# A change to a kernel

A Trainium2 kernel in raw Bass. Each change is traced through the code before it is run; then its result is given, and at the end why.

## The inputs

From the reference program:

~~~python
kernel_name = 'mk_xattn_ffn_d1_seqx_r4_a0ad05'
~~~

The reference program's inputs, by name, type and shape:

~~~text
x: float32 [4, 1024, 256]
ctx_1024: float32 [4, 77, 256]
L0_xattn_Wq: float32 [256, 256]
L0_xattn_Wkv: float32 [256, 512]
L0_xattn_Wout: float32 [256, 256]
L0_xattn_bout: float32 [256]
L0_ffn_w_fc: float32 [1024, 256]
L0_ffn_b_fc: float32 [1024]
L0_ffn_w_proj: float32 [256, 1024]
L0_ffn_b_proj: float32 [256]
~~~

## The kernel

This version passes the check below. Parts that the changes do not touch are left out, as marked.

~~~python
from contextlib import ExitStack
import concourse.bass as bass
from concourse import mybir
F32 = mybir.dt.float32
BF16 = mybir.dt.bfloat16
U32 = mybir.dt.uint32
I32 = mybir.dt.int32
ACT = mybir.ActivationFunctionType
ALU = mybir.AluOpType
AXX = mybir.AxisListType.X
P = 128
B, N, D = 4, 1024, 256
CTX = 77
HEADS, DH = 16, 16
HID = 4 * D
# ... lines 16 to 18 left out
TT = N // P
KT = -(-(CTX + N) // P)
KEYS = KT * P
KD = D // P
KH = HID // P
GH = 4
GROUPS = HEADS // GH
CHUNK = 512
CHUNKS = N // CHUNK
SUB = CHUNK // P
# ... lines 29 to 31 left out
GUARD = SLOTS * DH
ROWS = GUARD + 3
# ... lines 34 to 38 left out
VW = DH + 1
def chunk_steps():
    steps = []
    for c in range(CHUNKS):
        segs = []
        for t in range(KT):
            first = max(c * CHUNK, P * t - CTX) if t else c * CHUNK
            if first < (c + 1) * CHUNK:
                segs.append((t, first, (c + 1) * CHUNK - first))
        while segs:
            t, first, n = segs.pop(0)
            step = [(t, first, n, 0)]
            for s in segs:
                if n + s[2] <= CHUNK and n < CHUNK:
                    step.append((*s, n))
                    segs.remove(s)
                    break
            steps.append((c, step))
    return steps
# ... lines 58 to 78 stand in the diff
        for d, item in ((2, ("hamax", 2 * p)), (3, ("hq", 2 * p)), (4, ("hamax", 2 * p + 1)), (5, ("hq", 2 * p + 1)),
# ... lines 80 to 91 stand in the diff
        at[14 + 2 * t].append(("v", t))
# ... lines 93 to 100 stand in the diff
            at[12 + 16 * i + 2 * n].append(("wT", 4 * i + n))
    for g in range(GROUPS):
        for c in range(CHUNKS):
            s = NS * g + CHUNK_LAST[c] + 2
# ... lines 105 to 123 stand in the diff
    for s in SECTIONS:
        items = [it for k in range(SLOT_N) for it in slot_items(s, k) if it[0] in IN_BANK]
        used = [0] * NBANK
        for n, it in enumerate(items):
            where[s, it] = (n % NBANK, used[n % NBANK])
            used[n % NBANK] += 1
        base[s], step[s] = list(total), used
        total = [a + REPEAT.get(s, 1) * u for a, u in zip(total, used)]
    return where, base, step
BANK_AT, BANK_BASE, BANK_STEP = bank_counts()
class Where:
    def __init__(self, section, att=None, it=0):
        self.section, self.it = section, it
# ... lines 137 to 142 stand in the diff
            self.section == "pro" and used == 0
def build(nc, x, ctx_in, Wq, Wkv, Wout, bout, w_fc, b_fc, w_proj, b_proj, out):
    with ExitStack() as ctx:
        def sb(name, shape, dt=F32):
            return ctx.enter_context(nc.sbuf_tensor(name, shape, dt))
        def sem(name):
            return ctx.enter_context(nc.semaphore(name))
        ident = sb("ident", [P, P])
        ident_b = sb("ident_b", [P, P], BF16)
        mask = sb("mask", [P, P], BF16)
# ... lines 153 to 157 left out
        wq = sb("wq", [P, KD, D])
        wk = sb("wk", [P, KD, D])
        wv = sb("wv", [P, KD, D])
# ... lines 161 to 163 left out
        x_in = sb("x_in", [P, TT, D])
        ctx_rows = sb("ctx_rows", [CTX, D])
# ... lines 166 to 169 left out
        q_stack = sb("q_stack", [P, 2, GH, N], BF16)
# ... lines 171 to 173 left out
        probs = sb("probs", [P, 2, GH, CHUNK])
        o_rows = sb("o_rows", [P, 2, CHUNK])
        o_rec = sb("o_rec", [P, SUB * GH])
        att = sb("att", [P, TT, D])
        attT = sb("attT", [P, 2, KD, P])
# ... lines 179 to 182 left out
        xqT = sb("xqT", [P, 2, KD, P], BF16)
        hid = sb("hid", [P, 2, HID])
        hq = sb("hq", [P, 2, HID], BF16)
        hT = sb("hT", [P, 2, KH, P], BF16)
# ... lines 187 to 190 left out
        squares = sb("squares", [P, 2, CHUNK], BF16)
# ... lines 192 to 195 left out
        over = sb("over", [2 * GH, KD], BF16)
# ... lines 197 to 202 left out
        var = sb("var", [P, SUB])
        rs = sb("rs", [P, SUB])
        rt = sb("rt", [P, SUB])
        amax = sb("amax", [P, 2048 // BLK])
        magic = sb("magic", [P, 2048 // BLK])
        psS = ctx.enter_context(nc.psum_tensor("psS", [P, 4, CHUNK], F32))
# ... lines 209 to 214 stand in the diff
        presets = sem("presets")
# ... lines 216 to 228 stand in the diff
        dve_o = sem("dve_o")
        dve_g = sem("dve_g")
        xn_ready = sem("xn_ready")
        pool_mid = sem("pool_mid")
        parts_ready = sem("parts_ready")
        v_copied = sem("v_copied")
        stacked = [sem("stacked0"), sem("stacked1")]
        lead_ready = sem("lead_ready")
        mid_ready = sem("mid_ready")
        squared = sem("squared")
# ... lines 239 to 242 left out
        fcw_loaded = sem("fcw_loaded")
        biases_loaded = sem("biases_loaded")
        bfc_loaded = sem("bfc_loaded")
        guard_scored = sem("guard_scored")
        guard_read = sem("guard_read")
# ... lines 248 to 253 stand in the diff
        o_copied = sem("o_copied")
        att_ready = sem("att_ready")
        x1_ready = sem("x1_ready")
        x1_read = sem("x1_read")
        x1_biased = sem("x1_biased")
# ... lines 259 to 264 stand in the diff
        bfc_rest = x_res[0:3, SUB:TT, :].rearrange("p a b -> p (a b)")
        bias_parts = [xq[0:3, :, :].rearrange("p a b -> p (a b)")] + \
            [hT[0:3, i, :, :].rearrange("p a b -> p (a b)") for i in range(2)]
        block = ctx.enter_context(nc.Block())
        def taken(w, item):
            n, used, _ = w.bank(item)
            return bank_free[n], used + 1
        def read_flag(eng, b):
            eng.wait_ge(flag_ready, b + 1)
            eng.sem_inc(flag_seen, 1)
            return eng.value_load(flag_i[0:1, 0:1], min_val=0, max_val=2 * GH) > 0
        def sections(eng, emit):
# ... lines 277 to 280 left out
            emit(Where("last", B - 1))
            emit(Where("epi"))
        @block.sync
        def _(sp):
            def load(dst, src, s):
# ... lines 286 to 297 stand in the diff
                load(wo[:, :, :], Wout.rearrange("(k p) n -> p k n", p=P), biases_loaded)
                load(bout_all[:, :], bout.rearrange("(a d) -> a d", a=1).to_broadcast([P, D]), biases_loaded)
                load(bproj_all[:, :], b_proj.rearrange("(a d) -> a d", a=1).to_broadcast([P, D]), biases_loaded)
            def stack(b, g):
                buf, hf, lo = g % 2, g // 2, 64 * (g % 2)
                sp.wait_ge(parts_ready, b * UNITS + 5 * (hf + 1))
                if not (isinstance(b, int) and b == 0 and g < 2):
                    sp.wait_ge(pair_scored, (b * GROUPS + g - 1) * 2 * NS)
                for s in range(SLOTS):
                    sp.dma_start(q_stack[DH * s:DH * (s + 1), buf, :, :],
                                 q_parts[lo:lo + 64, hf, Q_PART[s], :]).then_inc(stacked[buf], 16)
                    sp.dma_start(k_stack[DH * s:DH * (s + 1), buf, :, :],
                                 k_parts[lo:lo + 64, hf, K_PART[s], :]).then_inc(stacked[buf], 16)
            def place_guard(b, g, guarded):
                with sp.If(guarded):
                    sp.wait_ge(guard_split, (b * GROUPS + g + 1) * 4)
# ... lines 314 to 316 left out
                with sp.Else():
                    sp.sem_inc(guard_placed, 48)
            def emit(w):
                a = w.att
                stages = SECTIONS[w.section]
                if "att" in stages:
                    guarded = read_flag(sp, a)
                    place_guard(a, 0, guarded)
                    if "prep" in stages:
# ... lines 326 to 332 stand in the diff
                        late_loads()
                for k in range(SLOT_N):
                    if "att" in stages and k % NS == NS - 1 and k // NS < GROUPS - 1:
                        place_guard(a, k // NS + 1, guarded)
                    if "att" in stages and k in (NS, 2 * NS):
# ... lines 338 to 340 left out
                    for item in slot_items(w.section, k):
# ... lines 342 to 354 left out
                        if kind == "proj":
                            sp.wait_ge(*taken(w, item))
# ... lines 357 to 361 left out
            for s in y_stored:
                sp.wait_ge(s, 16 * (B * TT // 4 + 1))
        @block.gpsimd
        def _(pool):
            pool.memset(ident[:, :], 0.0).then_inc(pool_mid, 1)
            pool.memset(mask[:, :], 0.0).then_inc(pool_mid, 1)
            pool.wait_ge(pool_mid, 2)
            pool.affine_select(out=ident[:, :], in_=ident[:, :], compare_op=ALU.not_equal, fill=1.0, base=0,
                               pattern=[[-1, P]], channel_multiplier=1).then_inc(pool_mid, 1)
            pool.affine_select(out=mask[:, :], in_=mask[:, :], compare_op=ALU.is_ge, fill=HIDDEN_SCORE, base=0,
                               pattern=[[1, P]], channel_multiplier=-1).then_inc(consts, 1)
            pool.memset(zero[:, :], 0.0).then_inc(consts, 1)
            pool.wait_ge(pool_mid, 3)
            pool.tensor_copy(ident_b[:, :], ident[:, :]).then_inc(consts, 1)
            pool.wait_ge(consts, 3)
            pool.memset(v_aug[:, :, :, DH:VW], 1.0).then_inc(pool_set, 1)
            pool.wait_ge(pool_set, 1)
            pool.memset(k_stack[GUARD:ROWS, :, :, :], 1.0).then_inc(pool_set, 1)
            pool.wait_ge(pool_set, 2)
            pool.memset(q_stack[GUARD:ROWS, :, :, :].bitcast(F32), 0.0).then_inc(pool_set, 1)
# ... lines 382 to 387 stand in the diff
                            pool.wait_ge(biases_loaded, 16 * 3)
                            for t in range(TT):
# ... lines 390 to 405 stand in the diff
                                pool.wait_ge(pv_done, w.att * SLOT_N + NS * (n + 1))
                            pool.tensor_tensor(v_aug[:, :, GH * n:GH * (n + 1), 0:DH],
                                               v_new[:, :, DH * GH * n:DH * GH * (n + 1)]
                                               .rearrange("p t (h d) -> p t h d", d=DH),
# ... lines 410 to 423 stand in the diff
                def exp(k, pair):
                    act.wait_ge(pair_scored, a * 2 * SLOT_N + 2 * k + pair + 1)
                    if k >= 2 or not isinstance(a, int) or a > 0:
                        act.wait_ge(pv_done, a * SLOT_N + k - 1)
                    n = sum(s[2] for s in STEPS[k % NS][1])
                    act.activation(probs[:, k % 2, 2 * pair:2 * pair + 2, 0:n], psS[:, 2 * pair:2 * pair + 2, 0:n],
                                   ACT.Exp, scale=DH ** -0.5).then_inc(probs_ready, 1)
                def copy_o(b, gc):
                    act.wait_ge(pv_done, b * SLOT_N + NS * (gc // CHUNKS) + CHUNK_LAST[gc % CHUNKS] + 1)
                    if gc >= 2 or not isinstance(b, int) or b > 0:
                        act.wait_ge(att_ready, b * GROUPS * CHUNKS + gc - 1)
                    act.copy(o_rows[:, gc % 2, :], psO[:, :]).then_inc(o_copied, 1)
                def read_out(item):
                    kind, t = item
                    n, used, _ = w.bank(item)
# ... lines 439 to 441 left out
                    if kind == "ctxT":
                        last = act.copy(xcT[:, :, 0:CTX], halves[:, :, 0:CTX])
                    if kind == "xnT":
                        last = act.copy(xcT[:, :, CTX + P * t:CTX + P * (t + 1)], halves)
                    if kind == "v":
                        if t == 0 and w.section != "pro":
# ... lines 448 to 454 stand in the diff
                        if t >= 2:
                            act.wait_ge(*taken(w, ("proj", t - 2)))
                        last = act.copy(hT[:, t % 2, :, :].rearrange("p k n -> p (k n)"), ps[:, :].bitcast(BF16))
# ... lines 458 to 464 stand in the diff
                        for s in stacked:
                            act.wait_ge(s, 16 * 2 * SLOTS * (2 * a + hf + 1))
                    act.wait_ge(bank_full[n], used + 1)
                    act.copy(parts[:, hf, 0, lo:hi], psD[n][:, 0:hi - lo]).then_inc(lead_ready, 1)
                    act.wait_ge(*taken(w, item))
                    act.copy(parts[:, hf, 1, lo:hi], rest[:, t % 2, 0:hi - lo]).then_inc(mid_ready, 1)
                if "att" in stages:
                    if w.section == "first":
                        act.wait_ge(presets, 2)
                    exp(0, 0)
                    exp(0, 1)
                if "ffn" in stages:
                    copy_o(w.ffn, GROUPS * CHUNKS - 1)
                for k in range(SLOT_N):
                    attends = "att" in stages and k + 1 < SLOT_N
# ... lines 480 to 485 stand in the diff
                            leading_parts(item)
                        if item[0] == "fc":
                            t, half = item[1] // 2, item[1] % 2
                            n, used, _ = w.bank(item)
                            act.wait_ge(bank_full[n], used + 1)
                            if t >= 2:
                                act.wait_ge(hq_ready, TT * w.ffn + t - 1)
# ... lines 493 to 500 left out
        def _(dve):
            def chain(s, ins, count):
                ins.then_inc(s, 1)
                dve.wait_ge(s, count)
            def layer_norm(src, dst, s, c0):
                for t in range(SUB):
                    last = dve.bn_stats(stats[:, t, :], src[:, t, :])
# ... lines 508 to 527 left out
                for t in range(SUB):
                    last = dve.tensor_scalar(dst[:, t, :], src[:, t, :], mean[:, t:t + 1], rs[:, t:t + 1],
# ... lines 530 to 543 left out
                return dve.tensor_tensor(q.rearrange("p (a k) -> p a k", k=BLK), vb, mb, ALU.subtract)
            def quantise(v, q, n, s, c0):
                exponents(v, n, s, c0)
                return round_off(v, q, n, s, c0)
            dve.memset(xcT[:, :, CTX + N:KEYS], 0.0)
            dve.memset(ones3[:, :], 1.0)
# ... lines 550 to 565 stand in the diff
                                  ident[:, :].rearrange("p (g d h) -> p g h d", g=2, d=DH), AXX,
                                  ALU.add).then_inc(presets, 1)
            def emit(w):
                a = w.att
                stages = SECTIONS[w.section]
                def guard(g):
                    G = a * GROUPS + g
                    with dve.If(guarded):
                        for j in range(GH):
                            for qt in range(TT):
                                dve.wait_ge(guard_scored, G * GH * TT + j * TT + qt + 1)
# ... lines 577 to 587 left out
                    with dve.Else():
                        dve.sem_inc(guard_read, GH * TT)
                        dve.sem_inc(guard_split, 4)
                def handle(item):
                    kind, t = item
                    if kind in IN_BANK and kind not in BY_ACT and kind != "fc":
                        n, used, _ = w.bank(item)
                        ps = psD[n]
                        dve.wait_ge(bank_full[n], used + 1)
                        def evac(ins, ready=None):
                            ins.then_inc(bank_free[n], 1)
                            if ready is not None:
# ... lines 600 to 611 stand in the diff
                        dve.wait_ge(lead_ready, w.prep * UNITS + t + 1)
# ... lines 613 to 619 stand in the diff
                        c0 = 4 * w.prep
                        dve.wait_ge(*taken(w, ("norm", UNITS - 1)))
                        dve.tensor_reduce(norm_q[:, :], norms[:, :, 0:2], AXX, ALU.max)
                        chain(dve_b, dve.tensor_reduce(norm_k[:, :], norms[:, :, 2:5], AXX, ALU.max), c0 + 1)
                        chain(dve_b, dve.tensor_tensor(norm_q[:, :], norm_q[:, :], norm_k[:, :], ALU.mult), c0 + 2)
                        dve.tensor_scalar(over[:, :], norm_q[:, :], SAFE_SQ, None, ALU.is_gt).then_inc(over_ready, 1)
                    if kind == "flag":
                        c0 = 4 * w.prep + 2
                        chain(dve_b, dve.tensor_reduce(flag_new[:, :], ps[0:1, 0:KD], AXX, ALU.max), c0 + 1)
                        chain(dve_b, dve.tensor_tensor(flag_f[:, :], flag_f[:, :], flag_new[:, :], ALU.max), c0 + 2)
                        dve.sem_inc(bank_free[n], 1)
# ... lines 631 to 649 left out
                    if kind in ("oT", "oTl"):
                        b, t = (a, t) if kind == "oT" else (w.ffn, GROUPS * CHUNKS - 1)
                        g, c = t // CHUNKS, t % CHUNKS
                        rows = ps[:, :].rearrange("p (a b) -> p a b", b=32)
                        dve.reciprocal(o_rec[:, :], rows[:, :, DH]).then_inc(dve_o, 1)
                        dve.wait_ge(dve_o, b * GROUPS * CHUNKS + t + 1)
                        rec = o_rec[:, :].rearrange("p (s j) -> p s j", s=SUB)
                        dst = att[:, SUB * c:SUB * (c + 1), 64 * g:64 * (g + 1)]
                        evac(dve.tensor_tensor(dst.rearrange("p s (j d) -> p s j d", d=DH),
# ... lines 659 to 674 stand in the diff
                        evac(dve.tensor_copy(xqT[:, t % 2, :, :].rearrange("p k n -> p (k n)"),
                                             ps[:, 0:P].bitcast(BF16)))
                    if kind == "hamax":
                        dve.wait_ge(*taken(w, ("fc", 2 * t)))
                        dve.wait_ge(*taken(w, ("fc", 2 * t + 1)))
                        exponents(hid[:, t % 2, :], HID, dve_hq, 4 * (TT * w.ffn + t))
                    if kind == "hq":
                        round_off(hid[:, t % 2, :], hq[:, t % 2, :], HID, dve_hq,
                                  4 * (TT * w.ffn + t)).then_inc(hq_ready, 1)
                    if kind == "proj":
                        dve.wait_ge(x1_biased, 2 * w.ffn + t // SUB + 1)
                        dve.wait_ge(y_stored[t % 4], 16 * (TT // 4 * w.ffn + t // 4 + 1))
# ... lines 687 to 689 left out
                    guard(0)
                for k in range(SLOT_N):
                    if "att" in stages and k % NS == NS - 1 and k // NS < GROUPS - 1:
                        guard(k // NS + 1)
                    for item in slot_items(w.section, k):
                        handle(item)
# ... lines 696 to 705 stand in the diff
                def handle(item):
                    kind, t = item
                    if kind not in IN_BANK:
                        return
                    n, used, fresh = w.bank(item)
                    ps = psD[n]
                    if not fresh:
                        pe.wait_ge(bank_free[n], used)
                    if kind == "ctxT":
                        pe.wait_ge(ctx_loaded, 16 * (w.prep + 1))
                        for kk in range(KD):
                            last = pe.transpose(ps[:, kk * P:kk * P + CTX], ctx_rows[:, kk * P:(kk + 1) * P],
                                                ident[0:CTX, 0:CTX])
                    if kind == "xnT":
                        pe.wait_ge(xn_ready, 2 * w.prep + t // SUB + 1)
# ... lines 721 to 740 stand in the diff
                    if kind == "flag":
                        pe.wait_ge(over_ready, w.prep + 1)
                        last = pe.matmul(ps[:, 0:KD], ones8[:, :], over[:, :], start=True, stop=True)
                    if kind == "wT":
                        i = t % 4
                        pe.wait_ge(w_taken, t // 4 + 1)
                        for kk in range(2):
                            for h in range(2):
                                src = (2 * i + h) * D + kk * P if t < 4 else h * HID + (2 * i + kk) * P
                                last = pe.transpose(ps[:, 64 * (2 * kk + h):64 * (2 * kk + h + 1)].bitcast(BF16),
                                                    w_quant[:, src:src + P], ident_b[:, :])
                    if kind in ("oT", "oTl"):
                        b, t = (a, t) if kind == "oT" else (w.ffn, GROUPS * CHUNKS - 1)
                        pe.wait_ge(o_copied, b * GROUPS * CHUNKS + t + 1)
                        for s in range(SUB):
                            last = pe.transpose(ps[:, s * P:(s + 1) * P], o_rows[:, t % 2, s * P:(s + 1) * P],
# ... lines 757 to 766 stand in the diff
                                             start=(kk == 0), stop=(kk == KD - 1))
                    if kind == "xqT":
                        pe.wait_ge(xq_ready, 2 * w.ffn + t // SUB + 1)
                        for kk in range(KD):
                            last = pe.transpose(ps[:, kk * P // 2:(kk + 1) * P // 2].bitcast(BF16),
                                                xq[:, t % SUB, kk * P:(kk + 1) * P], ident_b[:, :])
                    if kind == "fc":
                        tt, half = t // 2, t % 2
                        cols = slice(512 * half, 512 * (half + 1))
                        pe.wait_ge(*taken(w, ("xqT", tt)))
                        if w.section == "loop" and item == ("fc", 0):
                            pe.wait_ge(bfc_placed, 48)
                        pe.matmul(ps[:, :], ones3[:, :], bfc3[:, cols], start=True, stop=False)
                        for kk in range(KD):
                            last = pe.matmul(ps[:, :], xqT[:, tt % 2, kk, :], wfc[:, kk, cols],
                                             start=False, stop=(kk == KD - 1))
                    if kind == "hT":
                        pe.wait_ge(hq_ready, TT * w.ffn + t + 1)
                        for kk in range(KH):
                            last = pe.transpose(ps[:, kk * P // 2:(kk + 1) * P // 2].bitcast(BF16),
                                                hq[:, t % 2, kk * P:(kk + 1) * P], ident_b[:, :])
                    if kind == "proj":
                        pe.wait_ge(*taken(w, ("hT", t)))
                        for kk in range(KH):
                            last = pe.matmul(ps[:, 0:D], hT[:, t % 2, kk, :], wproj[:, kk, :],
                                             start=(kk == 0), stop=(kk == KH - 1))
                    last.then_inc(bank_full[n], 1)
                def guard(g):
# ... lines 795 to 797 left out
                    with pe.If(guarded):
                        if g or w.section != "first":
                            pe.wait_ge(probs_ready, a * 2 * SLOT_N + 2 * NS * g)
                        for j in range(GH):
                            for qt in range(TT):
                                if j or qt:
                                    pe.wait_ge(guard_read, G * GH * TT + j * TT + qt)
                                keys = CTX + P * (qt + 1)
                                for bank in range(-(-keys // 512)):
                                    lo, hi = 512 * bank, min(512 * (bank + 1), keys)
                                    m0 = max(lo, keys - P)
                                    last = pe.matmul(psS[:, bank, 0:hi - lo],
                                                     q_stack[0:GUARD, buf, j, P * qt:P * (qt + 1)],
                                                     k_stack[0:GUARD, buf, j, lo:hi], start=True, stop=(m0 >= hi))
                                    if m0 < hi:
                                        last = pe.matmul(psS[:, bank, m0 - lo:hi - lo], mask[:, :],
                                                         ident_b[:, m0 - keys + P:hi - keys + P],
                                                         start=False, stop=True)
                                last.then_inc(guard_scored, 1)
                        pe.wait_ge(guard_read, (G + 1) * GH * TT)
                        for qt in range(TT):
                            last = pe.transpose(psS[0:GH, 2 + qt // 4, P * (qt % 4):P * (qt % 4 + 1)],
                                                neg_max[:, qt, :], ident[:, :])
                        last.then_inc(guard_T, 1)
                        pe.wait_ge(guard_placed, 48 * (G + 1))
                    with pe.Else():
                        pe.sem_inc(guard_scored, GH * TT)
                        pe.sem_inc(guard_T, 1)
                def pv(k):
# ... lines 827 to 833 stand in the diff
                        gc = CHUNKS * g + c
                        if gc or w.section != "first":
                            pe.wait_ge(o_copied, a * GROUPS * CHUNKS + gc)
                    for s, (t, first, n, off) in enumerate(segs):
                        for j in range(GH):
                            h = GH * g + j
                            last = pe.matmul(psO[32 * j:32 * j + VW, first - c * CHUNK:first - c * CHUNK + n],
# ... lines 841 to 844 left out
                    last.then_inc(pv_done, 1)
                def score_pair(k, pair):
                    g, (c, segs) = k // NS, STEPS[k % NS]
                    buf = g % 2
                    if k:
# ... lines 850 to 865 stand in the diff
                for k in range(SLOT_N):
                    if "att" in stages and k + 1 < SLOT_N:
                        if (k + 1) % NS == 0:
                            guard((k + 1) // NS)
                        score_pair(k + 1, 0)
# ... lines 871 to 880 left out
def kernel(**inputs):
# ... lines 882 to 887 left out
    for name in _INS:
        a = _np.ascontiguousarray(inputs[name])
        arrays[f"in_{name}_dram"] = a
        args.append(nc.dram_tensor(f"in_{name}_dram", a.shape, _mybir.dt.from_np(a.dtype), kind="ExternalInput").ap())
    shape, dtype = _OUT
    args.append(nc.dram_tensor("out_0_dram", shape, _mybir.dt.from_np(_np.dtype(dtype)), kind="ExternalOutput").ap())
# ... lines 894 to 896 left out
~~~

## The check

Each version is built for the chip and then run in the instruction-level simulator with its race detector on. The run must end, and the outputs must be finite and agree with the reference within bounds. A version can fail by a data race, a semaphore race, a deadlock, NaN or inf, wrong values, a read of memory that it has not written, or a refusal by the build. The simulator fills memory that was never written with NaN and refuses most reads of bytes that still belong to an earlier tile. The race detector takes semaphore waits and drains, with what follows from them, as order. Queue order serves between TensorE's matmuls and transposes, except in the row-tile case below; on another engine it does not order a compute instruction's write after an earlier compute instruction's read, whatever the distance. It also counts as data races, when nothing orders them, two engines on one PSUM bank and 32-partition quadrant, reads included; two matmuls from different row tiles of one tiling mode into one bank and quadrant; and two Pool instructions in which different Q7 cores both read or both write the same 16 partitions, the cores being counted from each operand's start partition. A wait on an engine's compute instruction covers its earlier compute instructions. Most reads of SBUF or PSUM bytes last written under another tensor's name are refused, padding included.

## Change 1, to the kernel above

~~~diff
--- before.py
+++ after.py
@@ -58,21 +58,23 @@
 STEPS = chunk_steps()
 NS = len(STEPS)
 SLOT_N = GROUPS * NS
+def diagonal(seg):
+    t, first, n, _ = seg
+    return max(min(P * t - CTX + P, first + n) - first, 0)
+CUT_STEPS = [sum(any(diagonal(s) for s in segs) for _, segs in STEPS[:i]) for i in range(NS + 1)]
 CHUNK_LAST = [max(i for i, (c, _) in enumerate(STEPS) if c == cc) for cc in range(CHUNKS)]
 UNITS = 10
+PIECE = (0, 2, 1, 3, 4)
 K_COLS = [(0, 512), (512, 1024), (1024, KEYS)]
 def plan():
     at = [[] for _ in range(SLOT_N)]
-    at[1].append(("oTl", 0))
-    for t in range(TT):
-        s = t if t < SUB else t + 1
-        at[s].append(("attT", t))
-        at[s + 1].append(("wout", t))
-    for c, s in enumerate((5, 21)):
-        at[s].append(("ln2", c))
-        at[s + 2].append(("q2", c))
-    for p in range(TT // 2):
-        s = 9 + 10 * p
+    at[0].append(("oTl", 0))
+    for i in range(SUB):
+        at[1 + i].append(("attT", SUB + i))
+        at[2 + i].append(("wout", SUB + i))
+    at[7].append(("ln2", 1))
+    at[18].append(("q2", 1))
+    for p, s in enumerate((3, 14, 25, 35)):
         for t in (2 * p, 2 * p + 1):
             at[s].append(("xqT", t))
             at[s + 1] += [("fc", 2 * t), ("fc", 2 * t + 1)]
@@ -80,12 +82,17 @@
                         (5, ("hT", 2 * p)), (6, ("proj", 2 * p)), (7, ("hT", 2 * p + 1)), (8, ("proj", 2 * p + 1))):
             at[s + d].append(item)
     at[14].append(("xres", 0))
+    for i in range(SUB):
+        at[42 + i // 2].append(("attT", i))
+        at[43 + i // 2].append(("wout", i))
+    at[45].append(("ln2", 0))
+    at[47].append(("q2", 0))
     at[3].append(("ctxT", 0))
-    at[2].append(("ln1", 0))
-    at[6].append(("ln1", 1))
+    at[1].append(("ln1", 0))
+    at[5].append(("ln1", 1))
     for t in range(TT):
         at[4 + t if t < SUB else 5 + t].append(("xnT", t))
-    for n, s in enumerate((13, 15, 17, 20, 22, 28, 30, 32, 35, 37)):
+    for n, s in enumerate((13, 15, 17, 19, 21, 27, 29, 31, 33, 36)):
         at[s].append(("qk", n))
         at[s + 3].append(("norm", n))
     for t in range(KT):
@@ -93,8 +100,8 @@
     at[32] += [("vcopy", 0), ("vcopy", 1)]
     at[37].append(("vcopy", 2))
     at[SLOT_N - 1].append(("vcopy", 3))
-    at[41].append(("over", 0))
-    at[43].append(("flag", 0))
+    at[40].append(("over", 0))
+    at[42].append(("flag", 0))
     for i in range(2):
         at[8 + 16 * i].append(("wquant", i))
         for n in range(4):
@@ -105,19 +112,57 @@
             if s < SLOT_N:
                 at[s].append(("oT", CHUNKS * g + c))
     return at
+def first_plan():
+    items = [("ctxT", 0), ("ln1", 0), ("arrange", 0)] + [("xnT", t) for t in range(SUB)] + [("qk", 0), ("ln1", 1), ("qk", 1)]
+    items += [("xnT", t) for t in range(SUB, TT)]
+    for n in range(UNITS):
+        if n >= 2:
+            items.append(("qk", n))
+        if n >= 1:
+            items.append(("norm", n - 1))
+        if n >= 2:
+            items.append(("v", n - 2))
+    items += [("v", KT - 1), ("norm", UNITS - 1)]
+    return [items + [("over", 0), ("flag", 0)] + [("vcopy", g) for g in range(GROUPS)]]
+def last_plan():
+    def fc(t):
+        return [("fc", 2 * t), ("fc", 2 * t + 1)]
+    items = [("xqT", 0), *fc(0), ("oTl", 0), ("xqT", 1), ("attT", 4), ("attT", 5), ("hamax", 0), ("wout", 4), *fc(1),
+             ("hq", 0), ("wout", 5), ("attT", 6), ("attT", 7), ("xqT", 2), ("hamax", 1), ("hT", 0), ("wout", 6),
+             ("wout", 7), *fc(2), ("hq", 1), ("proj", 0), ("ln2", 1), ("xqT", 3), ("hT", 1), *fc(3), ("hamax", 2),
+             ("proj", 1), ("hq", 2), ("q2", 1), ("hamax", 3), ("hT", 2), ("xqT", 4), *fc(4), ("proj", 2)]
+    for t in range(3, TT):
+        items.append(("hq", t))
+        if t + 2 < TT:
+            items.append(("xqT", t + 2))
+        if t + 1 < TT:
+            items.append(("hamax", t + 1))
+        items.append(("hT", t))
+        if t + 2 < TT:
+            items += fc(t + 2)
+        items.append(("proj", t))
+    return [items]
 PLAN = plan()
+PLANS = {"pro": first_plan(), "epi": last_plan()}
 STAGE = {k: "ffn" for k in ("oTl", "attT", "wout", "ln2", "q2", "xqT", "fc", "hamax", "hq", "hT", "proj")}
 STAGE.update({k: "prep" for k in ("ctxT", "ln1", "xnT", "qk", "norm", "v", "vcopy", "over", "flag")})
 STAGE.update({k: "weights" for k in ("wquant", "wT")})
 STAGE["oT"] = STAGE["xres"] = "att"
+STAGE["arrange"] = "prep"
 IN_BANK = ("attT", "wout", "xqT", "fc", "hT", "proj", "ctxT", "xnT", "qk", "norm", "v", "flag", "oT", "oTl", "wT")
 NBANK = 3
 BY_ACT = ("ctxT", "xnT", "v", "attT", "hT")
 SECTIONS = {"pro": ("prep",), "first": ("att", "prep", "weights"), "loop": ("att", "ffn", "prep"),
             "last": ("att", "ffn"), "epi": ("ffn",)}
 REPEAT = {"loop": B - 2}
+def stage_of(item):
+    kind, t = item
+    if kind in ("attT", "wout") and t < SUB or kind in ("ln2", "q2") and t == 0:
+        return "att"
+    return STAGE[kind]
 def slot_items(section, k):
-    return [it for it in PLAN[k] if STAGE[it[0]] in SECTIONS[section]]
+    plan = PLANS.get(section, PLAN)
+    return [it for it in plan[k] if stage_of(it) in SECTIONS[section]] if k < len(plan) else []
 def bank_counts():
     where, base, step = {}, {}, {}
     total = [0] * NBANK
@@ -137,6 +182,8 @@
         self.att = att
         self.ffn = B - 1 if section == "epi" else (None if att is None else att - 1)
         self.prep = 0 if section == "pro" else (None if att is None else att + 1)
+    def batch(self, item):
+        return self.att if stage_of(item) == "att" else self.ffn
     def bank(self, item):
         n, used = BANK_AT[self.section, item]
         return n, BANK_BASE[self.section][n] + used + self.it * BANK_STEP[self.section][n], \
@@ -209,6 +256,7 @@
         psO = ctx.enter_context(nc.psum_tensor("psO", [P, CHUNK], F32))
         psD = [ctx.enter_context(nc.psum_tensor(f"psD{i}", [P, CHUNK], F32)) for i in range(NBANK)]
         w_loaded = sem("w_loaded")
+        wv_loaded = sem("wv_loaded")
         w_taken = sem("w_taken")
         consts = sem("consts")
         pool_set = sem("pool_set")
@@ -216,13 +264,13 @@
         bfc_parts = sem("bfc_parts")
         bfc_placed = sem("bfc_placed")
         dve_w = sem("dve_w")
-        x_loaded = sem("x_loaded")
+        x_loaded = [sem("x_loaded0"), sem("x_loaded1")]
         ctx_loaded = sem("ctx_loaded")
         xres_loaded = sem("xres_loaded")
         xres_biased = sem("xres_biased")
         bank_full = [sem(f"bank_full{i}") for i in range(NBANK)]
         bank_free = [sem(f"bank_free{i}") for i in range(NBANK)]
-        dve_init = sem("dve_init")
+        w_arranged = sem("w_arranged")
         dve_ln = [sem("dve_ln1"), sem("dve_ln2")]
         dve_hq = sem("dve_hq")
         dve_qk = sem("dve_qk")
@@ -248,6 +296,8 @@
         guard_T = sem("guard_T")
         guard_split = sem("guard_split")
         guard_placed = sem("guard_placed")
+        pool_seen = sem("pool_seen")
+        hidden = sem("hidden")
         pair_scored = sem("pair_scored")
         probs_ready = sem("probs_ready")
         pv_done = sem("pv_done")
@@ -259,6 +309,7 @@
         xq_ready = sem("xq_ready")
         hq_ready = sem("hq_ready")
         y_stored = [sem(f"y_stored{i}") for i in range(4)]
+        wqk_rows = [hid[:, i, 0:KD * D].rearrange("p (k n) -> p k n", k=KD) for i in range(2)]
         w_rows = hid[:, :, :].rearrange("p a b -> p (a b)")
         w_quant = hq[:, :, :].rearrange("p a b -> p (a b)")
         bfc_rows = x_res[0:3, 0:SUB, :].rearrange("p a b -> p (a b)")
@@ -286,12 +337,12 @@
                 sp.dma_start(dst, src).then_inc(s, 16)
             for s in y_stored:
                 sp.sem_inc(s, 16)
-            load(x_in[:, 0:SUB, :], x[0, 0:CHUNK].rearrange("(t p) d -> p t d", p=P), x_loaded)
-            load(wk[:, :, :], Wkv[:, 0:D].rearrange("(k p) n -> p k n", p=P), w_loaded)
-            load(wq[:, :, :], Wq.rearrange("(k p) n -> p k n", p=P), w_loaded)
-            load(x_in[:, SUB:TT, :], x[0, CHUNK:N].rearrange("(t p) d -> p t d", p=P), x_loaded)
+            load(x_in[:, 0:SUB, :], x[0, 0:CHUNK].rearrange("(t p) d -> p t d", p=P), x_loaded[0])
             load(ctx_rows[:, :], ctx_in[0], ctx_loaded)
-            load(wv[:, :, :], Wkv[:, D:2 * D].rearrange("(k p) n -> p k n", p=P), w_loaded)
+            load(wqk_rows[0], Wq.rearrange("(k p) n -> p k n", p=P), w_loaded)
+            load(wqk_rows[1], Wkv[:, 0:D].rearrange("(k p) n -> p k n", p=P), w_loaded)
+            load(x_in[:, SUB:TT, :], x[0, CHUNK:N].rearrange("(t p) d -> p t d", p=P), x_loaded[1])
+            load(wv[:, :, :], Wkv[:, D:2 * D].rearrange("(k p) n -> p k n", p=P), wv_loaded)
             def late_loads():
                 load(w_rows.rearrange("p (t d) -> p t d", d=D), w_fc.rearrange("(t p) d -> p t d", p=P), fcw_loaded)
                 load(bfc_rows, b_fc.rearrange("(a d) -> a d", a=1).to_broadcast([3, HID]), bfc_loaded)
@@ -326,7 +377,7 @@
                         sp.wait_ge(parts_ready, UNITS * (a + 1))
                         for c in range(2):
                             load(x_in[:, SUB * c:SUB * (c + 1), :],
-                                 x[w.prep].rearrange("(c t p) d -> c p t d", p=P, c=2)[c], x_loaded)
+                                 x[w.prep].rearrange("(c t p) d -> c p t d", p=P, c=2)[c], x_loaded[c])
                         load(ctx_rows[:, :], ctx_in[w.prep], ctx_loaded)
                     stack(a, 1)
                     if "weights" in stages:
@@ -382,6 +433,8 @@
             pool.wait_ge(pool_set, 3)
             def emit(w):
                 for k in range(SLOT_N):
+                    if "att" in SECTIONS[w.section]:
+                        hide(w.att, k)
                     for kind, n in slot_items(w.section, k):
                         if kind == "xres":
                             pool.wait_ge(xres_loaded, 16 * (w.att + 1))
@@ -390,16 +443,17 @@
                                 pool.tensor_tensor(x_res[:, t, :], x_res[:, t, :], bout_all[:, :],
                                                    ALU.add).then_inc(xres_biased, 1)
                         if kind == "qk":
-                            hf, u = n // 5, n % 5
+                            hf, u = n // 5, PIECE[n % 5]
                             parts, lo, hi = (q_parts, CHUNK * u, CHUNK * (u + 1)) if u < 2 else \
                                 (k_parts, *K_COLS[u - 2])
+                            if n >= 2:
+                                pool.wait_ge(*taken(w, ("norm", n - 2)))
+                            pool.wait_ge(lead_ready, w.prep * UNITS + n + 1)
+                            pool.tensor_tensor(squares[:, n % 2, 0:hi - lo], parts[:, hf, 0, lo:hi],
+                                               parts[:, hf, 0, lo:hi], ALU.mult).then_inc(squared, 1)
                             pool.wait_ge(mid_ready, w.prep * UNITS + n + 1)
                             pool.tensor_tensor(parts[:, hf, 2, lo:hi], rest[:, n % 2, 0:hi - lo],
                                                parts[:, hf, 1, lo:hi], ALU.subtract).then_inc(parts_ready, 1)
-                            if n >= 2:
-                                pool.wait_ge(*taken(w, ("norm", n - 2)))
-                            pool.tensor_tensor(squares[:, n % 2, 0:hi - lo], parts[:, hf, 0, lo:hi],
-                                               parts[:, hf, 0, lo:hi], ALU.mult).then_inc(squared, 1)
                         if kind == "vcopy":
                             pool.wait_ge(*taken(w, ("v", KT - 1)))
                             if w.section != "pro":
@@ -410,14 +464,34 @@
                                                zero[:, :].unsqueeze(2).unsqueeze(3).to_broadcast([P, KT, GH, DH]),
                                                ALU.add).then_inc(v_copied, 1)
                         if kind == "ln2":
-                            pool.wait_ge(x1_read, 2 * w.ffn + n + 1)
+                            pool.wait_ge(x1_read, 2 * w.batch((kind, n)) + n + 1)
                             for t in range(SUB):
                                 last = pool.tensor_tensor(x1[:, SUB * n + t, :], x1[:, SUB * n + t, :],
                                                           bproj_all[:, :], ALU.add)
                             last.then_inc(x1_biased, 1)
+            def hide(a, k):
+                g, (c, segs) = k // NS, STEPS[k % NS]
+                cut = [(seg, diagonal(seg)) for seg in segs if diagonal(seg) > 0]
+                if not cut:
+                    return
+                pool.wait_ge(probs_ready, a * 2 * SLOT_N + 2 * k + 2)
+                pool.sem_inc(pool_seen, 1)
+                for (t, first, n, off), m in cut:
+                    block = probs[:, k % 2, :, off:off + m]
+                    last = pool.affine_select(out=block, in_=block, compare_op=ALU.is_ge, fill=0.0,
+                                              base=first - (P * t - CTX), pattern=[[0, GH], [1, m]],
+                                              channel_multiplier=-1)
+                last.then_inc(hidden, 1)
             sections(pool, emit)
         @block.scalar
         def _(act):
+            def arrange():
+                for i, wt in enumerate((wq, wk)):
+                    act.wait_ge(w_loaded, 16 * 2)
+                    for kk in range(KD):
+                        act.copy(wt[:, kk, :].rearrange("p (g d h) -> p g d h", g=GROUPS, d=DH),
+                                 wqk_rows[i][:, kk, :].rearrange("p (g h d) -> p g d h", g=GROUPS, d=DH)
+                                 ).then_inc(w_arranged, 1)
             def emit(w):
                 a = w.att
                 stages = SECTIONS[w.section]
@@ -448,7 +522,7 @@
                             act.wait_ge(v_copied, GROUPS * w.prep)
                         last = act.copy(v_new[:, t, :], ps[:, 0:D])
                     if kind == "attT":
-                        if t >= 2:
+                        if t % SUB >= 2:
                             act.wait_ge(*taken(w, ("wout", t - 2)))
                         last = act.copy(attT[:, t % 2, :, :], halves)
                     if kind == "hT":
@@ -458,7 +532,7 @@
                     last.then_inc(bank_free[n], 1)
                 def leading_parts(item):
                     t = item[1]
-                    hf, u = t // 5, t % 5
+                    hf, u = t // 5, PIECE[t % 5]
                     n, used, _ = w.bank(item)
                     parts, lo, hi = (q_parts, CHUNK * u, CHUNK * (u + 1)) if u < 2 else (k_parts, *K_COLS[u - 2])
                     if w.section != "pro" and u == 0:
@@ -480,6 +554,8 @@
                     if attends:
                         exp(k + 1, 0)
                     for item in slot_items(w.section, k):
+                        if item[0] == "arrange":
+                            arrange()
                         if item[0] in BY_ACT:
                             read_out(item)
                         if item[0] == "qk":
@@ -550,16 +626,6 @@
             dve.memset(ones8[:, :], 1.0)
             dve.memset(flag_f[:, :], 0.0)
             dve.memset(psO[:, :], 0.0).then_inc(presets, 1)
-            def arrange(wt, c0):
-                for kk in range(KD):
-                    chain(dve_init, dve.tensor_copy(
-                        amax_w[:, kk, :].rearrange("p (g d h) -> p g d h", g=GROUPS, d=DH),
-                        wt[:, kk, :].rearrange("p (g h d) -> p g d h", g=GROUPS, d=DH)), c0 + kk + 1)
-                chain(dve_init, dve.tensor_copy(wt[:, :, :], amax_w[:, :, :]), c0 + KD + 1)
-            amax_w = hid[:, 0, 0:KD * D].rearrange("p (k n) -> p k n", k=KD)
-            dve.wait_ge(w_loaded, 16 * 3)
-            arrange(wk, 0)
-            arrange(wq, KD + 1)
             dve.wait_ge(consts, 3)
             with nc.allow_low_precision("zeros and ones"):
                 dve.tensor_reduce(head_sum[:, :].rearrange("p (g h) -> p g h", g=2),
@@ -600,12 +666,11 @@
                                 dve.wait_ge(bank_free[n], used + 1)
                                 dve.sem_inc(ready, 1)
                     if kind == "ln1":
-                        dve.wait_ge(x_loaded, 16 * (2 * w.prep + 1 + t) if w.section == "pro" else
-                                    16 * 2 * (w.prep + 1))
+                        dve.wait_ge(x_loaded[t], 16 * (w.prep + 1))
                         layer_norm(x_in[:, SUB * t:SUB * (t + 1), :], x_in[:, SUB * t:SUB * (t + 1), :], dve_ln[0],
                                    15 * (2 * w.prep + t)).then_inc(xn_ready, 1)
                     if kind == "qk":
-                        hf, u = t // 5, t % 5
+                        hf, u = t // 5, PIECE[t % 5]
                         parts, lo, hi = (q_parts, CHUNK * u, CHUNK * (u + 1)) if u < 2 else (k_parts, *K_COLS[u - 2])
                         if t >= 2:
                             dve.wait_ge(parts_ready, w.prep * UNITS + t - 1)
@@ -613,7 +678,7 @@
                         evac(dve.tensor_tensor(rest[:, t % 2, 0:hi - lo], ps[:, 0:hi - lo], parts[:, hf, 0, lo:hi],
                                                ALU.subtract))
                     if kind == "norm":
-                        hf, u = t // 5, t % 5
+                        hf, u = t // 5, PIECE[t % 5]
                         lo, hi = (CHUNK * u, CHUNK * (u + 1)) if u < 2 else K_COLS[u - 2]
                         evac(dve.tensor_reduce(norms[:, hf, u:u + 1], ps[0:2 * GH, 0:hi - lo], AXX, ALU.max))
                     if kind == "over":
@@ -659,16 +724,18 @@
                                                rows[:, :, 0:DH].rearrange("p (s j) d -> p s j d", s=SUB),
                                                rec.unsqueeze(3).to_broadcast([P, SUB, GH, DH]), ALU.mult), att_ready)
                     if kind == "wout":
-                        dve.wait_ge(xres_biased, TT * w.ffn + t + 1)
+                        dve.wait_ge(xres_biased, TT * w.batch(item) + t + 1)
                         evac(dve.tensor_tensor(x1[:, t, :], ps[:, 0:D], x_res[:, t, :], ALU.add), x1_ready if t == TT - 1 else None)
                     if kind == "ln2":
-                        c0 = 20 * (2 * w.ffn + t)
+                        c0 = 20 * (2 * w.batch(item) + t)
                         dve.wait_ge(*taken(w, ("wout", SUB * (t + 1) - 1)))
                         chain(dve_ln[1], layer_norm(x1[:, SUB * t:SUB * (t + 1), :], xn2[:, :, :], dve_ln[1], c0),
                               c0 + 16)
                         dve.sem_inc(x1_read, 1)
                     if kind == "q2":
-                        c0 = 20 * (2 * w.ffn + t)
+                        c0 = 20 * (2 * w.batch(item) + t)
+                        if w.section == "first":
+                            dve.wait_ge(bfc_placed, 48)
                         quantise(xn2[:, :, :].rearrange("p t d -> p (t d)"), xq[:, :, :].rearrange("p t d -> p (t d)"),
                                  SUB * D, dve_ln[1], c0 + 16).then_inc(xq_ready, 1)
                     if kind == "xqT":
@@ -696,10 +763,7 @@
             sections(dve, emit)
         @block.tensor
         def _(pe):
-            pe.wait_ge(consts, 3)
-            pe.wait_ge(presets, 2)
-            pe.wait_ge(pool_set, 3)
-            pe.wait_ge(dve_init, 2 * (KD + 1))
+            pe.wait_ge(consts, 1)
             def emit(w):
                 a = w.att
                 stages = SECTIONS[w.section]
@@ -721,20 +785,26 @@
                         for kk in range(KD):
                             last = pe.transpose(ps[:, kk * P:(kk + 1) * P], x_in[:, t, kk * P:(kk + 1) * P], ident[:, :])
                     if kind == "qk":
-                        hf, u = t // 5, t % 5
+                        hf, u = t // 5, PIECE[t % 5]
                         wt, lo, hi = (wq, CTX + CHUNK * u, CTX + CHUNK * (u + 1)) if u < 2 else (wk, *K_COLS[u - 2])
-                        pe.wait_ge(*taken(w, ("xnT", TT - 1)))
+                        if w.section == "pro" and t == 0:
+                            pe.wait_ge(w_arranged, 2 * KD)
+                        pe.wait_ge(*taken(w, ("xnT", SUB - 1 if hi <= CTX + CHUNK else TT - 1)))
                         for kk in range(KD):
                             last = pe.matmul(ps[:, 0:hi - lo], wt[:, kk, hf * P:(hf + 1) * P], xcT[:, kk, lo:hi],
                                              start=(kk == 0), stop=(kk == KD - 1))
                     if kind == "v":
+                        if w.section == "pro" and t == 0:
+                            pe.wait_ge(wv_loaded, 16)
                         pe.wait_ge(*taken(w, ("xnT", TT - 1)))
                         for kk in range(KD):
                             last = pe.matmul(ps[:, 0:D], xcT[:, kk, P * t:P * (t + 1)], wv[:, kk, :],
                                              start=(kk == 0), stop=(kk == KD - 1))
                     if kind == "norm":
-                        hf, u = t // 5, t % 5
+                        hf, u = t // 5, PIECE[t % 5]
                         lo, hi = (CHUNK * u, CHUNK * (u + 1)) if u < 2 else K_COLS[u - 2]
+                        if w.section == "pro" and t == 0:
+                            pe.wait_ge(presets, 2)
                         pe.wait_ge(squared, w.prep * UNITS + t + 1)
                         last = pe.matmul(ps[0:2 * GH, 0:hi - lo], head_sum[:, :], squares[:, t % 2, 0:hi - lo],
                                          start=True, stop=True)
@@ -757,10 +827,12 @@
                                                 ident[:, :])
                     if kind == "attT":
                         if t in (0, SUB):
-                            pe.wait_ge(att_ready, GROUPS * CHUNKS * w.ffn + GROUPS * CHUNKS - 1 + t // SUB)
+                            pe.wait_ge(att_ready, GROUPS * CHUNKS * (w.batch(item) + 1) - 1 + t // SUB)
                         for kk in range(KD):
                             last = pe.transpose(ps[:, kk * P:(kk + 1) * P], att[:, t, kk * P:(kk + 1) * P], ident[:, :])
                     if kind == "wout":
+                        if w.section == "first" and t == 0:
+                            pe.wait_ge(biases_loaded, 16 * 3)
                         pe.wait_ge(*taken(w, ("attT", t)))
                         for kk in range(KD):
                             last = pe.matmul(ps[:, 0:D], attT[:, t % 2, kk, :], wo[:, kk, :],
@@ -827,7 +899,10 @@
                     g, (c, segs) = k // NS, STEPS[k % NS]
                     i = k % NS
                     first_of_chunk = i == 0 or i - 1 in CHUNK_LAST
-                    pe.wait_ge(probs_ready, a * 2 * SLOT_N + 2 * k + 2)
+                    if CUT_STEPS[i + 1] > CUT_STEPS[i]:
+                        pe.wait_ge(hidden, (a * GROUPS + g) * CUT_STEPS[NS] + CUT_STEPS[i + 1])
+                    else:
+                        pe.wait_ge(probs_ready, a * 2 * SLOT_N + 2 * k + 2)
                     if i == 0:
                         pe.wait_ge(v_copied, a * GROUPS + g + 1)
                     if first_of_chunk:
@@ -850,16 +925,13 @@
                         pe.wait_ge(probs_ready, a * 2 * SLOT_N + 2 * (k - 1) + pair + 1)
                     for j in (2 * pair, 2 * pair + 1):
                         for t, first, n, off in segs:
-                            diag = P * t - CTX
-                            m = min(diag + P, first + n) - first
                             last = pe.matmul(psS[:, j, off:off + n], k_stack[0:ROWS, buf, j, P * t:P * (t + 1)],
-                                             q_stack[0:ROWS, buf, j, first:first + n], start=True, stop=(m <= 0))
-                            if m > 0:
-                                last = pe.matmul(psS[:, j, off:off + m], ident_b[:, :],
-                                                 mask[:, first - diag:first - diag + m], start=False, stop=True)
+                                             q_stack[0:ROWS, buf, j, first:first + n], start=True, stop=True)
                     last.then_inc(pair_scored, 1)
                 if "att" in stages:
                     guarded = read_flag(pe, a)
+                    if w.section == "first":
+                        pe.wait_ge(pool_set, 3)
                     guard(0)
                     score_pair(0, 0)
                     score_pair(0, 1)
~~~

### Trace

1. Hunks in order.
 - Plan: `diagonal`, `CUT_STEPS`, `PIECE`; slots moved; `first_plan`, `last_plan`, `stage_of`, `batch`.
 - Semaphores: adds `wv_loaded`, `w_arranged`, `pool_seen`, `hidden`; splits `x_loaded`; drops `dve_init`. `wqk_rows` is a view of `hid`.
 - SP: new load order.
 - Pool: `hide` on `probs`; in `qk`, squares move ahead of the third part.
 - ACT: `arrange`; the `attT` wait uses `t % SUB`.
 - DVE: the weight rearrangement is removed; `ln2`, `q2` and `wout` counts use `batch`.
 - PE: starting waits are scattered; `pv` waits `hidden`; the mask matmul is removed.

2. Step table. KT=9. Chunk 0 packs as t0(512), t1(461), t2+t4(333+77), t3(205). Chunk 1 gives t0..t4 at 512 each, t5, t6+t8, t7. So NS=12, SLOT_N=48, CHUNK_LAST=[3,11].
 Diagonals: chunk 0 t0 gives 51, t4 gives 563 clipped to 512, minus 435 = 77. Chunk 1 t0..t3 give 0, t4 gives 51, t8 gives 77. Cut steps are 0-3 and 8-11, so `CUT_STEPS[NS]` is 8.
 `hidden` rises 8 per group in step order, matching `(a * GROUPS + g) * CUT_STEPS[NS] + CUT_STEPS[i + 1]`.

3. Is the predicate right? `base=first - (P * t - CTX)`, multiplier -1, last pattern step 1: keep where first+i >= P*t-CTX+p. For t0, base 77 keeps p <= 77+i. For t8, base 0 with i < 77 zeroes p >= 77, so padding keys never count. Out and in are the same fp32 SBUF block over 128 partitions, legal for Pool. The local name `block` lies inside `hide` only.

4. `probs` ordering. Pool waits `2 * k + 2`, so both ACT pairs are complete. PE `pv` waits `hidden`, posted by the last select, after its sibling and after Pool's wait; uncut columns are thus ordered too. `exp(k)` waits `pv_done` k-1, meaning pv(k-2) is done, hence hide(k-2). Both selects of one step start at partition 0, so the Q7 cores line up. `pool_seen` has no printed waiter.

5. Without the mask, can exp overflow? `over` multiplies the largest q and k norms over all keys, future ones included, so an unguarded batch is bounded for future keys as well. Under a guard, `neg_max` comes from masked scores, so a future key could exceed it; that needs extreme inputs. The residue is small.

6. Can Pool, now tied to slots, deadlock with pv? Slot 14 `xres` waits an SP load; the printed SP path there needs scores and proj, not pv(15). `vcopy` 3 in slot 47 wants pv_done 48, that is pv(47), whose hide(47) comes first in the same slot. `vcopy` 2 in slot 37 wants pv(35). `ln2` 0 in slot 45 wants DVE's LN, fed by wout 3 (44), attT 3 (43), oT 6 (41), pv(39). `qk` n waits norm n-2: qk2 at 17 against norm0 at 16, qk9 at 36 against norm7 at 34. No cycle.

7. Pool `qk`: `parts_ready` now follows squares, so it covers more than before. DVE's `rest` wait at t-1 means Pool's t-2 ended. In the prologue, qk4 on DVE needs Pool qk2, which needs norm0, listed earlier.

8. `PIECE` maps n to u = 0,2,1,3,4. u==0 still falls at n=0 and 5, keeping the `stacked` wait first of each half. `norms[:, hf, u]` keeps q in 0:2 and k in 2:5. qk0 reads xcT 77..589 and qk1 reads 0..512; xnT 3 ends at 589, and ACT's ctxT copy is earlier than xnT 3. n=5 moves to slot 27, needing stack 3, issued by SP at k=24 after group 1's scores: available.

9. Removed PE start waits. `consts` 1 comes from the mask select, after `ident` on Pool. `presets` 2 is taken at prologue norm 0, before qk2, so `head_sum`, `ones8`, the xcT padding (first read at qk4) and psO are covered. `pool_set` 3 precedes the first score and, through Pool's `consts` 3 wait, covers `ident_b` before wT and guard. `w_arranged` 2*KD=4 is exactly two loops of KD. `wv_loaded` precedes v 0.

10. `arrange`: both loads share `w_loaded`, and 32 is the full sum. Each view of `hid` is 512 wide and fully loaded. SP overwrites `hid` in `late_loads` only after `parts_ready` UNITS, which descends from PE's `w_arranged` wait. ACT copies have three free dimensions, with input and output shapes equal.

11. `x_in`: one semaphore per half, wait 16*(prep+1), one load per prep. Reload waits all parts, after the transposes.

12. Split FFN. Order of `dve_ln[1]`: ln2 0 (45), q2 0 (47), next section ln2 1 (7), q2 1 (18): 20*(2b+t) increases. Does q2 1 spoil `magic` between hamax 3 (slot 18) and hq 3 (19)? `at[18].append(("q2", 1))` runs before the p loop, so q2 comes first in slot 18; closed. xq is read by xqT 2,3 at 14, whose evacuation DVE has waited for. In `first`, q2 0 waits `bfc_placed` 48 before overwriting the bias parts in xq; SP's placing lines are not all printed.

13. x1 halves: old proj 0-3 end by slot 22, new wout 0-3 come at 43-44; proj 7 at 43, wout 7 at 5. `att_ready` for attT 0 is 8a+7, reached by oT 6 at 41; for attT 4, 8(ffn+1), by oTl at 0. Next oT 0 writes `att` at slot 5, after wout's bank waits. In slot 43 wout 0,1 stand before attT 2,3, satisfying ACT's wait. attT 0 and 4 need earlier wout reads finished: their `bank_full` comes from PE instructions issued after those wouts. `wout` in `first` waits `biases_loaded` 48.

14. Epilogue list: attT and wout 4-7, xqT, hamax, hq, hT, proj 0-7 and fc 0-15 each occur once. hq t follows its hamax with no other exponent user between: q2 1 lies after hq 2 and before hamax 3. xqT 0-3 precede q2 1, xqT 4 follows. fc of tile 4 needs hq 2, listed earlier; attT 6 needs wout 4, listed earlier. Every dependency points backward, so three banks in list order advance.

15. Forecast: no fault is found in the printed lines. The riskiest new access is Pool's in-place select on `probs`, closed by `pool.wait_ge(probs_ready, ...)` before it and `pe.wait_ge(hidden, ...)` after it. Remaining doubt lies in unprinted SP placement of `bfc_placed` and in guarded overflow. A pass is expected.

Verdict before the run: it passes the check (chance of passing: 78 in 100).

### Result

The version passed the check.

## Why change 1 passed

A near version failed with a semaphore race:

~~~text
SemaphoreRace: DVE (I-3194) waits for semaphore $108 x_loaded >= 16, which can be met by SP (I-56) (incremented it to 16) and also by SP (I-60) (incremented it to 32): on hardware the wait may pass after either.
~~~

From that version to this one (the hunks that bear on the fault; 2 others are left out):

~~~diff
--- before.py
+++ after.py
@@ -264,5 +265,5 @@
         bfc_placed = sem("bfc_placed")
         dve_w = sem("dve_w")
-        x_loaded = sem("x_loaded")
+        x_loaded = [sem("x_loaded0"), sem("x_loaded1")]
         ctx_loaded = sem("ctx_loaded")
         xres_loaded = sem("xres_loaded")
@@ -337,10 +338,10 @@
             for s in y_stored:
                 sp.sem_inc(s, 16)
-            load(x_in[:, 0:SUB, :], x[0, 0:CHUNK].rearrange("(t p) d -> p t d", p=P), x_loaded)
+            load(x_in[:, 0:SUB, :], x[0, 0:CHUNK].rearrange("(t p) d -> p t d", p=P), x_loaded[0])
             load(ctx_rows[:, :], ctx_in[0], ctx_loaded)
             load(wqk_rows[0], Wq.rearrange("(k p) n -> p k n", p=P), w_loaded)
             load(wqk_rows[1], Wkv[:, 0:D].rearrange("(k p) n -> p k n", p=P), w_loaded)
-            load(x_in[:, SUB:TT, :], x[0, CHUNK:N].rearrange("(t p) d -> p t d", p=P), x_loaded)
-            load(wv[:, :, :], Wkv[:, D:2 * D].rearrange("(k p) n -> p k n", p=P), w_loaded)
+            load(x_in[:, SUB:TT, :], x[0, CHUNK:N].rearrange("(t p) d -> p t d", p=P), x_loaded[1])
+            load(wv[:, :, :], Wkv[:, D:2 * D].rearrange("(k p) n -> p k n", p=P), wv_loaded)
             def late_loads():
                 load(w_rows.rearrange("p (t d) -> p t d", d=D), w_fc.rearrange("(t p) d -> p t d", p=P), fcw_loaded)
@@ -377,5 +378,5 @@
                         for c in range(2):
                             load(x_in[:, SUB * c:SUB * (c + 1), :],
-                                 x[w.prep].rearrange("(c t p) d -> c p t d", p=P, c=2)[c], x_loaded)
+                                 x[w.prep].rearrange("(c t p) d -> c p t d", p=P, c=2)[c], x_loaded[c])
                         load(ctx_rows[:, :], ctx_in[w.prep], ctx_loaded)
                     stack(a, 1)
@@ -666,6 +667,5 @@
                                 dve.sem_inc(ready, 1)
                     if kind == "ln1":
-                        dve.wait_ge(x_loaded, 16 * (2 * w.prep + 1 + t) if w.section == "pro" else
-                                    16 * 2 * (w.prep + 1))
+                        dve.wait_ge(x_loaded[t], 16 * (w.prep + 1))
                         layer_norm(x_in[:, SUB * t:SUB * (t + 1), :], x_in[:, SUB * t:SUB * (t + 1), :], dve_ln[0],
                                    15 * (2 * w.prep + t)).then_inc(xn_ready, 1)
~~~

The place most easily broken is the prologue's first `ln1`. SP issues both halves of `x_in` without a wait between them, and DVE must start on the first half alone. `x_loaded = [sem("x_loaded0"), sem("x_loaded1")]` with `dve.wait_ge(x_loaded[t], 16 * (w.prep + 1))` keeps it right: for prep 0 the value 16 is the full sum of the only load on that semaphore.

The near version put both loads on one `x_loaded`. Its wait `16 * (2 * w.prep + 1 + t)` is 16 for the prologue's t = 0. The message says that I-56, which brought the count to 16, and I-60, which brought it to 32, can both meet it. Later sections waited `16 * 2 * (w.prep + 1)`, the sum of all loads so far, so of the `x_loaded` waits only that early one was open. The repair also gives the `wv` load its own `wv_loaded`; the near version's waits on `w_loaded` are not printed, and the message does not name them.

The rule comes from the message and agrees with the Trainium skill's DMA page: with two DMAs in flight on one semaphore, the later one's engine increments can fill the count before the earlier one has landed.

The kernel before the change had the same early wait. Why it passed there is not shown: `dve.wait_ge(w_loaded, 16 * 3)` stands ahead of it. That page says completion is not FIFO per issuing engine, so issue order alone is not an order to rely on for the chip.

The trace in hindsight. Step 11 decided it: "one semaphore per half, wait 16*(prep+1), one load per prep" is exactly the closing fact, and recounting gives 16 for prep 0. It did not, however, ask what a shared semaphore would have allowed, and step 15 named `probs` as the riskiest access instead; the near run points at the loads.

Step 12 left `bfc_placed` open on SP lines not printed, and step 8's "issued by SP at k=24" also rests partly on left-out lines. The pass settles both for the simulator. Step 5's overflow under a guard was a guess; the result settles it only for the inputs that were run.

To carry over. When a change lets a consumer start after the first of several DMA loads in flight, check that its wait equals the full sum of every load that may then be outstanding on that semaphore; otherwise each such load needs its own, unless the increments that the wait does not count are ordered after the wait or after the increments that it counts.
